# A change to a kernel

A Trainium2 kernel in raw Bass. Each change is traced through the code before it is run; then its result is given, and at the end why.

## The inputs

From the reference program:

~~~python
kernel_name = 'mk_cond_resid_d4_seqx_r8_c6db6d'
~~~

The reference program's inputs, by name, type and shape:

~~~text
x: float32 [8, 128, 512]
itok_B_1_7: int32 [8]
itok_Bx16_0_63: int32 [8, 16]
itok_B_207_1644: int32 [8]
itok_B_0_2: int32 [8]
pos_BxS: int32 [8, 128]
itok_B_0_7: int32 [8]
mask_BxS_bf1: bool [8, 128]
L0_cond_weight: float32 [512, 512]
L0_cond_bias: float32 [512]
L0_cond_lora_a_weights: float32 [8, 16, 512]
L0_cond_lora_b_weights: float32 [8, 512, 16]
L0_cond_scaling_factors: float32 [8]
L1_cond_Wq: float32 [4096, 512]
L1_cond_Wk: float32 [1024, 512]
L1_cond_Wv: float32 [1024, 512]
L1_cond_Wo: float32 [512, 4096]
L1_cond_q_norm_w: float32 [128]
L1_cond_k_norm_w: float32 [128]
L1_cond_k_cache: float32 [64, 32, 8, 128]
L1_cond_v_cache: float32 [64, 32, 8, 128]
L2_cond_W: float32 [512, 512]
L2_cond_lora_A: float32 [5, 512, 32]
L2_cond_lora_B_w: float32 [512, 32]
L3_cond_wq: float32 [512, 4096]
L3_cond_wk: float32 [512, 1024]
L3_cond_wv: float32 [512, 1024]
L3_cond_wo: float32 [4096, 512]
L3_cond_aq: float32 [8, 512, 16]
L3_cond_bq: float32 [8, 16, 4096]
L3_cond_ak: float32 [8, 512, 16]
L3_cond_bk: float32 [8, 16, 1024]
L3_cond_av: float32 [8, 512, 16]
L3_cond_bv: float32 [8, 16, 1024]
L3_cond_ao: float32 [8, 4096, 16]
L3_cond_bo: float32 [8, 16, 512]
~~~

## The kernel

This version passes the check below. Parts that the changes do not touch are left out, as marked.

~~~python
from contextlib import ExitStack
import numpy as np
import concourse.bass as bass
from concourse import mybir
F32 = mybir.dt.float32
F32R = mybir.dt.float32r
BF16 = mybir.dt.bfloat16
I32 = mybir.dt.int32
U8 = mybir.dt.uint8
ALU = mybir.AluOpType
ACT = mybir.ActivationFunctionType
AX = mybir.AxisListType
B, S, DM = 8, 128, 512
P = 128
CH = DM // P
HD = 128
G, HG = 8, 4
HALF = HD // 2
QW = HG * HD
KVW = 2 * HD
# ... lines 21 to 25 left out
STEPS = G * B
RANK0, RANK2, RANK3 = 16, 32, 16
OW = DM + RANK3
OH = OW // 2
BLOCK = 2 * RANK3
# ... lines 31 to 42 left out
class DenseSems:
    def __init__(self, sem, layer):
# ... lines 45 to 52 left out
        self.sum_done = sem(layer + "_sum_done")
        self.x_added = sem(layer + "_x_added")
class AttnSems:
    def __init__(self, sem, layer):
        self.wqkv_in = sem(layer + "_wqkv_in")
        self.wo_in = sem(layer + "_wo_in")
        self.wqkv_hi = sem(layer + "_wqkv_hi")
        self.wq_split = sem(layer + "_wq_split")
        self.wkv_split = sem(layer + "_wkv_split")
        self.wo_hi = sem(layer + "_wo_hi")
        self.wo_split = sem(layer + "_wo_split")
# ... lines 64 to 69 left out
        self.qk_hi = sem(layer + "_qk_hi")
        self.qk_lo = sem(layer + "_qk_lo")
# ... lines 72 to 75 left out
        self.q_done = sem(layer + "_q_done")
        self.kv_done = sem(layer + "_kv_done")
# ... lines 78 to 96 left out
        self.tables = sem(layer + "_tables")
# ... lines 98 to 101 left out
        self.hi, self.lo = hi, lo
    def __getitem__(self, key):
        return Pair(self.hi[key], self.lo[key])
def build(nc, d, out):
    ctx = ExitStack()
    with ctx:
# ... lines 108 to 117 left out
        wqkv = pair("wqkv", [P, CH, QW + KVW])
        wo_ao = pair("wo", [P, CH, OW])
        wo, ao = wo_ao[:, :, 0:DM], wo_ao[:, :, DM:OW]
        wqkv_st = sb("wqkv_st", [P, CH, QW + KVW])
        wo_st = sb("wo_st", [P, CH, DM])
# ... lines 123 to 152 left out
        a3 = [qT[:, 0:CH * 2 * BLOCK], oT[:, 0:CH * 2 * BLOCK]]
# ... lines 154 to 156 left out
        lora_scale = sb("lora_scale", [RANK0, B])
# ... lines 158 to 177 left out
        tp = [ps("tp0"), ps("tp1")]
        pq = ps("pq")
        pkv = ps("pkv")
# ... lines 181 to 193 left out
        a_hi, a_split = sem("a_hi"), sem("a_split")
        masks1_made, masks3_made = sem("masks1_made"), sem("masks3_made")
        a3_hi, a3_split, low3_done, low3_hi, low3_lo = (sem(n) for n in (
# ... lines 197 to 205 left out
        D0, A1, D2, A3 = DenseSems(sem, "d0"), AttnSems(sem, "a1"), DenseSems(sem, "d2"), AttnSems(sem, "a3")
# ... lines 207 to 220 left out
        def cnt(g, b, k, c=0):
            return g * (k * B) + (k * b + c)
        def steps(eng, step):
            step(0, 0)
            with eng.Fori(0, G - 1) as g:
                for b in range(1, B + 1):
                    step(g, b)
            for b in range(1, B):
                step(G - 1, b)
        def is_last(g, b):
            return isinstance(g, int) and g * B + b == STEPS - 1
        def next_group(g):
            return not isinstance(g, int) or g < G - 1
        block = ctx.enter_context(nc.Block())
        @block.sync
        def _(sp):
            sp.dma_start(ids[:], d["ids"]).then_inc(ids_in, 16)
            sp.dma_start(wo_st[:], d["w0"]).then_inc(D0.w_in, 16)
# ... lines 239 to 241 left out
            def load_a(src, b, rank):
                sp.dma_start(lora_a[:, b % 2, :, 0:rank], src).then_inc(a_in[b % 2], 16)
            for b in range(2):
                load_a(d["a0"][ids0[b]], b, RANK0)
                sp.dma_start(lora_b[b][0:RANK0], d["b0"][ids0[b]]).then_inc(b_in[b], 16)
# ... lines 247 to 256 left out
            sp.dma_start(wqkv_st[:], d["wqkv1"][0]).then_inc(A1.wqkv_in, 16)
            for b in range(2, B):
                sp.wait_ge(a_split, b - 1)
                load_a(d["a0"][ids0[b]], b, RANK0)
                sp.wait_ge(D0.sum_done, b - 1)
                sp.dma_start(lora_b[b % 2][0:RANK0], d["b0"][ids0[b]]).then_inc(b_in[b % 2], 16)
            sp.wait_ge(D0.w_split, CH)
            sp.dma_start(wo_st[:], d["wo1"][0]).then_inc(A1.wo_in, 16)
            sp.wait_ge(masks1_made, 1)
            def load_kv(g, b):
# ... lines 267 to 269 left out
                if not (isinstance(g, int) and g * B + b < 2):
                    sp.wait_ge(A1.vc_lo, cnt(g, b - 2, 1, 1))
                for j in range(NPP):
                    sp.dma_start(kv_st[PSIZE * (j % PPC):PSIZE * (j % PPC + 1), b % 2, j // PPC, :],
# ... lines 274 to 281 stand in the diff
            for b in range(B):
                load_kv(0, b)
                load_weights(A1, d["wqkv1"], d["wo1"], 0, b)
            with sp.Fori(1, G - 1) as g:
                for b in range(B):
                    load_kv(g, b)
                    load_weights(A1, d["wqkv1"], d["wo1"], g, b)
            for b in range(B):
                load_kv(G - 1, b)
            ids2 = load_ids(nc, sp, ids[0:1, B:2 * B], B, 4)
            for b in range(2):
                load_a(d["a2"][ids2[b]], b, RANK2)
            sp.wait_ge(A1.wq_split, CH * G)
            sp.dma_start(wqkv_st[:], d["wqkv3"][0]).then_inc(A3.wqkv_in, 16)
            sp.wait_ge(A1.wo_split, CH * G)
            sp.dma_start(wo_st[:], d["w2"]).then_inc(D2.w_in, 16)
            sp.wait_ge(A1.out_done, STEPS)
            sp.dma_start(lora_b[0][0:RANK2], d["b2"]).then_inc(b_in[0], 16)
            for b in range(2, B):
                sp.wait_ge(a_split, B + b - 1)
                load_a(d["a2"][ids2[b]], b, RANK2)
            sp.wait_ge(D2.w_split, CH)
            sp.dma_start(wo_st[:], d["wo3"][0]).then_inc(A3.wo_in, 16)
            ids3 = load_ids(nc, sp, ids[0:1, 2 * B:3 * B], B, 7)
            for b in range(B):
                if b < 2:
                    sp.wait_ge(a_split, 2 * B + b - 1)
                else:
                    sp.wait_ge(a3_split, b - 1)
                load_a(d["a3"][ids3[b]], b, 3 * RANK3)
            sp.wait_ge(b_zeroed, 1)
            def load_b(g, b):
                row, group = b % B, g + b // B
                used = not (isinstance(g, int) and g * B + b < 2)
                t, who = b % 2, ids3[row]
                if used:
                    sp.wait_ge(b_lo, cnt(g, b - 2, 1, 1))
                for name, rank0, lo, hi in (("bq3", 0, 0, QW), ("bk3", 0, QW, QW + HD),
                                            ("bv3", RANK3, QW + HD, QW + KVW)):
                    for part in range(3):
                        at = part * BLOCK + rank0
                        sp.dma_start(b_st[at:at + RANK3, t, lo:hi], d[name][who, group])\
                          .then_inc(A3.kv_in[t], 16)
                if used:
                    sp.wait_ge(A3.ao_split, cnt(g, b - 2, 1, 1))
                sp.dma_start(ao_st[:, t, :], d["ao3"][who, group]).then_inc(A3.ao_in[t], 16)
            for b in range(B):
                load_b(0, b)
                load_weights(A3, d["wqkv3"], d["wo3"], 0, b)
            with sp.Fori(1, G - 1) as g:
                for b in range(B):
                    load_b(g, b)
                    load_weights(A3, d["wqkv3"], d["wo3"], g, b)
            for b in range(B):
                load_b(G - 1, b)
            for b in range(B):
                if b < 2:
                    sp.wait_ge(A3.out_done, STEPS)
                else:
                    sp.wait_ge(final_sum, b - 1)
                sp.dma_start(lora_b[b % 2][0:RANK3], d["bo3"][ids3[b]]).then_inc(b_in[b % 2], 16)
# ... lines 343 to 347 left out
        def _(pe):
            def transposes(outs_ins):
# ... lines 350 to 356 stand in the diff
                        pe.wait_ge(D.t_lo, i - 1)
                    if kind == "out":
                        pe.wait_ge(D.x_added, b + 1)
                    transposes([(tp[i % 2][:, c * S:(c + 1) * S], x[:, b, c * P:(c + 1) * P])
                                for c in range(CH)]).then_inc(D.t_done, 1)
                before()
                flip("in", 0)
                for b in range(B):
                    if b + 1 < B:
                        if D is D0 and b == 1:
                            pe.wait_ge(x_in[1], 16)
                        flip("in", b + 1)
                    pe.wait_ge(D.t_lo, dense_at["in", b] + 1)
                    pe.wait_ge(a_split, B * (D is D2) + b + 1)
                    if b >= 1:
                        pe.wait_ge(D.low_sb, b)
                    low_rank(pkv, a_split_of(b % 2, rank), rank, b).then_inc(D.low_done, 1)
                    if b == 0:
                        pe.wait_ge(D.w_split, CH)
                    if b >= 2:
                        pe.wait_ge(D.x_added, b - 1)
                    for c in range(CH):
                        mm = sc[b % 2][:, 0:DM]
                        nc.tensor.matmul(mm, xT.hi[:, c, b], wo.hi[:, c], start=(c == 0), stop=False)
                        nc.tensor.matmul(mm, xT.hi[:, c, b], wo.lo[:, c], start=False, stop=False)
                        nc.tensor.matmul(mm, xT.lo[:, c, b], wo.hi[:, c], start=False, stop=False)
                    if b >= 1:
                        flip("out", b - 1)
                    pe.wait_ge(D.low_sb, b + 1)
# ... lines 386 to 391 stand in the diff
                    last = three(bank[0:rank, 0:S], a[:, c * rank:(c + 1) * rank],
                                 xT[:, c, b], c == 0, c == CH - 1)
                return last
            def attention(A, cached):
                nch = CC + 1 if cached else 1
                o_ps, kT_ps = (o_ps1, kT_ps1) if cached else (o_ps3, kT_ps3)
                def flip_cached(g, b):
                    pe.wait_ge(A.kv_in[b % 2], g * (16 * NPP * B // 2) + 16 * NPP * (b // 2 + 1))
                    transposes([(kcT_ps[:, c * P:(c + 1) * P], kv_st[:, b % 2, c, 0:HD])
                                for c in range(CC)]).then_inc(A.kc_t, 1)
                def flip_qk(g, b):
                    pe.wait_ge(A.roped_done, cnt(g, b, 1, 1) if cached else cnt(g, b, 2, 2))
                    if not cached:
                        pe.wait_ge(A.v_hi, cnt(g, b, 1, 1))
                    transposes([(kT_ps, roped[:, QW:QW + HD])]).then_inc(A.qk_t, 1)
                    transposes([(qT_ps[:, h * P:(h + 1) * P], roped[:, h * HD:(h + 1) * HD])
                                for h in range(HG)]).then_inc(A.qk_t, 1)
                def project_kv(g, b):
                    row = b % B
                    bank = pkv if cached else tp[1]
                    if not (isinstance(g, int) and g * B + b < 3) and cached:
                        pe.wait_ge(A.x_added, cnt(g, b, 1, -2))
                    if not (isinstance(g, int) and g * B + b < 1) and not cached:
                        pe.wait_ge(A.v_hi, cnt(g, b, 1))
                    for c in range(CH):
                        if row == 0:
                            pe.wait_ge(A.wkv_split, g * CH + CH * (b // B) + c + 1)
                        last = three(bank[:, 0:KVW], xT[:, c, row], wqkv[:, c, QW:QW + KVW], c == 0,
                                     cached and c == CH - 1)
                    if not cached:
                        last = nc.tensor.matmul(bank[:, 0:KVW], low_kv[:, row, :], b_kv[b % 2],
                                                start=False, stop=True)
                    last.then_inc(A.kv_done, 1)
                def project_q(g, b):
                    row = b % B
                    if cached and not (isinstance(g, int) and g * B + b < 2):
                        pe.wait_ge(A.o_lo, cnt(g, b, 1, -1))
                    for c in range(CH):
                        if row == 0:
                            pe.wait_ge(A.wq_split, g * CH + CH * (b // B) + c + 1)
                        last = three(pq[:], xT[:, c, row], wqkv[:, c, 0:QW], c == 0,
                                     cached and c == CH - 1)
                    if not cached:
                        pe.wait_ge(b_lo, cnt(g, b, 1, 1))
                        last = nc.tensor.matmul(pq[:], low_q[:, row, :], b_q[b % 2],
                                                start=False, stop=True)
                    last.then_inc(A.q_done, 1)
# ... lines 439 to 456 left out
                def project_out(g, b, heads):
# ... lines 458 to 469 left out
                    for h in heads:
                        o = oT[:, h * HD:(h + 1) * HD]
                        if b % B == 0:
                            pe.wait_ge(A.wo_split, g * CH + CH * (b // B) + h + 1)
# ... lines 474 to 490 left out
                def times_v(g, b, c):
# ... lines 492 to 495 left out
                        if cached:
                            pe.wait_ge(A.vc_lo, cnt(g, b, 1, 1))
# ... lines 498 to 510 stand in the diff
                    pe.wait_ge(A.kc_lo, cnt(g, b, 1, 1))
                    scores(g, b, [0, 1])
                    if not last:
                        project_kv(g, b + 1)
                    scores(g, b, [2, 3])
                    if not last:
                        project_q(g, b + 1)
                        pe.wait_ge(A.masked, cnt(g, b, HG, HG))
                        flip_cached(g, b + 1)
                    if not first:
                        project_out(g, b - 1, [0, 1, 2])
# ... lines 522 to 533 left out
                def step3(g, b):
                    first, last = isinstance(g, int) and g * B + b == 0, is_last(g, b)
                    pe.wait_ge(A.qk_lo, cnt(g, b, 2, 2))
                    scores(g, b, range(HG))
                    if not last:
                        project_q(g, b + 1)
                        project_kv(g, b + 1)
                    if not first:
                        project_out(g, b - 1, [0, 1])
                    pe.wait_ge(A.norm_done, cnt(g, b, 1, 1))
                    flip_p(g, b, 0)
                    if not last:
                        flip_qk(g, b + 1)
# ... lines 547 to 576 stand in the diff
                    pe.wait_ge(final_low, b - 1)
                nc.tensor.matmul(tp[b % 2][0:RANK3, 0:S], o_low[:, b, :], ident[:], start=True,
                                 stop=True, is_transpose=True).then_inc(final_t, 1)
            for b in range(B):
# ... lines 581 to 584 left out
                nc.tensor.matmul(sc[b % 2][:, 0:DM], o_lowT[:, b, :], lora_b[b % 2][0:RANK3],
                                 start=True, stop=True).then_inc(final_sum, 1)
        @block.scalar
# ... lines 588 to 594 stand in the diff
                    copy(xT.hi[:, :, b, :], tp[i % 2][:].rearrange("p (c s) -> p c s", c=CH))\
                        .then_inc(D.t_hi, 1)
                hi("in", 0)
                for b in range(B):
                    if b + 1 < B:
                        hi("in", b + 1)
                    if D is D0 and b == 0:
                        act.wait_ge(const_in, 16 * (6 + B))
                    act.wait_ge(D.low_done, b + 1)
                    if b >= 2:
                        act.wait_ge(D.sum_done, b - 1)
                    copy(low[0:rank, b % 2, :], pkv[0:rank, 0:S], scale=scale_of(b))\
                        .then_inc(D.low_sb, 1)
                    if b >= 1:
# ... lines 609 to 614 stand in the diff
                nc.scalar.activation(scratch[:, 0:2 * DM], scratch[:, 3 * DM:5 * DM], ACT.Sin)\
                    .then_inc(A.tables, 1)
                nc.scalar.activation(recip[:, 0:1], neg_half[:, 0:1], ACT.Exp)
            def attention(A, cached):
                nch = CC + 1 if cached else 1
                o_ps, kT_ps = (o_ps1, kT_ps1) if cached else (o_ps3, kT_ps3)
                def keys_hi(g, b):
                    act.wait_ge(A.kc_t, cnt(g, b, 1, 1))
                    copy(kT.hi[:, 0:CACHE], kcT_ps).then_inc(A.kc_hi, 1)
                def values_hi(g, b):
                    act.wait_ge(A.kv_in[b % 2], g * (16 * NPP * B // 2) + 16 * NPP * (b // 2 + 1))
                    copy(v.hi[:, b % 2, 0:CC, :], kv_st[:, b % 2, :, HD:KVW]).then_inc(A.vc_hi, 1)
                def take_kv(g, b):
                    if not (isinstance(g, int) and g * B + b == 0):
                        act.wait_ge(A.v_lo, cnt(g, b, 1))
                    act.wait_ge(A.kv_done, cnt(g, b, 1, 1))
                    bank = pkv if cached else tp[1]
                    copy(qkv[:, QW:QW + KVW], bank[:, 0:KVW]).then_inc(A.kv_sb, 1)
                    copy(v.hi[:, b % 2, CC, :], bank[:, HD:KVW]).then_inc(A.v_hi, 1)
                def take_q(g, b):
                    act.wait_ge(A.q_done, cnt(g, b, 1, 1))
                    copy(qkv[:, 0:QW], pq[:]).then_inc(A.q_sb, 1)
                def b_hi_of(g, b):
                    act.wait_ge(A.kv_in[b % 2], g * (BIN * B // 2) + BIN * (b // 2 + 1))
                    copy(b_q[b % 2], b_st[:, b % 2, 0:QW]).then_inc(b_hi, 1)
                    copy(b_kv[b % 2], b_st[:, b % 2, QW:QW + KVW]).then_inc(b_hi, 1)
                def qk_hi(g, b):
                    act.wait_ge(A.qk_t, cnt(g, b, 2, 1))
                    copy(kT.hi[:, CACHE:CACHE + S], kT_ps).then_inc(A.qk_hi, 1)
                    act.wait_ge(A.qk_t, cnt(g, b, 2, 2))
                    copy(qT.hi[:], qT_ps).then_inc(A.qk_hi, 1)
                def p_hi(g, b, c):
                    act.wait_ge(A.p_t, cnt(g, b, nch, c + 1))
                    copy(pT.hi[:, c % 3, :], pT_ps[c]).then_inc(A.p_hi, 1)
                def o_hi(g, b):
                    act.wait_ge(A.pv_done, cnt(g, b, nch, nch))
                    copy(oT.hi[:], o_ps).then_inc(A.o_hi, 1)
# ... lines 652 to 655 left out
                                         accum_out=denom[:, h:h + 1]).then_inc(A.exp_done, 1)
                def norm(g, b, h):
# ... lines 658 to 675 stand in the diff
                    exp(g, b, 1)
                    if not last:
                        take_kv(g, b + 1)
                    norm(g, b, 0)
# ... lines 680 to 688 stand in the diff
                    for c in range(nch):
                        p_hi(g, b, c)
                        if c == 2 and not last:
                            values_hi(g, b + 1)
# ... lines 693 to 718 stand in the diff
                for low_x, i in ((low_kv, 0), (low_q, 1)):
# ... lines 720 to 726 stand in the diff
        @block.vector
        def _(dve):
            vec = nc.vector
            count = [0]
            scored = dve.alloc_register("scored")
# ... lines 732 to 735 left out
            def split(src, dst, hi_sem, lo_sem, i):
                vec.tensor_copy(dst.hi, src).then_inc(hi_sem, 1)
                dve.wait_ge(hi_sem, i + 1)
                vec.tensor_tensor(dst.lo, src, dst.hi.bitcast(F32), ALU.subtract).then_inc(lo_sem, 1)
            def split_a(b, rank, before, arrived):
                dve.wait_ge(a_in[b % 2], arrived)
                src = lora_a[:, b % 2, :, 0:rank]
                dst = a_split_of(b % 2, rank)
                by_chunk = lambda t: t.rearrange("p (c r) -> p c r", c=CH)
                vec.tensor_copy(by_chunk(dst.hi), src).then_inc(a_hi, 1)
# ... lines 746 to 752 stand in the diff
                    split(wo_st[:, c], wo[:, c], D.w_hi, D.w_split, c)
                def lo(kind, b):
                    i = dense_at[kind, b]
                    dve.wait_ge(D.t_hi, i + 1)
                    vec.tensor_tensor(xT.lo[:, :, b, :], tp[i % 2][:].rearrange("p (c s) -> p c s", c=CH),
                                      xT.hi[:, :, b, :].bitcast(F32), ALU.subtract).then_inc(D.t_lo, 1)
                lo("in", 0)
                for b in range(B):
                    if b + 1 < B:
                        if b >= 1:
                            dve.wait_ge(D.low_done, b)
                        split_a(b + 1, rank, B * (D is D2), a_count(D, b + 1))
                        lo("in", b + 1)
                    if b >= 1:
                        lo("out", b - 1)
                    if with_bias:
                        dve.wait_ge(const_in, 16 * (6 + B))
                        link(vec.tensor_tensor(x[:, b, :], x[:, b, :], bias_bc, ALU.add))
                    dve.wait_ge(D.sum_done, b + 1)
# ... lines 772 to 777 stand in the diff
                link(vec.tensor_tensor(ang.rearrange("p (b e) -> p b e", b=B),
                                       pos.rearrange("p (b o) -> p b o", o=1).to_broadcast([P, B, HALF]),
# ... lines 780 to 785 left out
            def reduced(arg, quarter, A):
                link(vec.tensor_tensor(arg, ang, part, ALU.subtract))
# ... lines 788 to 792 left out
                vec.tensor_scalar(arg, arg, SIN_MAX, -SIN_MAX, ALU.min, ALU.max).then_inc(A.tables, 1)
# ... lines 794 to 800 left out
            def first_split(A):
                def between(b):
                    if b == 3:
                        dve.wait_ge(A.wqkv_in, 16)
                    if 3 <= b < 3 + CH:
                        c = b - 3
                        vec.tensor_copy(wqkv.hi[:, c], wqkv_st[:, c]).then_inc(A.wqkv_hi, 1)
                        dve.wait_ge(A.wqkv_hi, c + 1)
                        parts = [(QW, QW + KVW, A.wkv_split), (0, QW, A.wq_split)]
                        for lo, hi, done in parts if A is A1 else parts[::-1]:
                            vec.tensor_tensor(wqkv.lo[:, c, lo:hi], wqkv_st[:, c, lo:hi],
                                              wqkv.hi[:, c, lo:hi].bitcast(F32), ALU.subtract)\
                               .then_inc(done, 1)
                return between
# ... lines 815 to 823 stand in the diff
                       .then_inc(lo_sem, 1)
                def keys_lo(g, b):
                    lo(kT[:, 0:CACHE], kcT_ps, A.kc_hi, cnt(g, b, 1, 1), A.kc_lo)
                def qk_lo(g, b):
                    lo(kT[:, CACHE:CACHE + S], kT_ps, A.qk_hi, cnt(g, b, 2, 1), A.qk_lo)
                    lo(qT[:], qT_ps, A.qk_hi, cnt(g, b, 2, 2), A.qk_lo)
# ... lines 830 to 833 left out
                def norm_sums(g, b):
                    dve.wait_ge(A.kv_sb, cnt(g, b, 1, 1))
                    dve.wait_ge(A.q_sb, cnt(g, b, 1, 1))
                    for h in range(HG + 1):
                        part = qkv[:, h * HD:(h + 1) * HD]
                        vec.tensor_tensor_reduce(
                            out=squares[:, h * HD:(h + 1) * HD], in0=part, in1=part, scale=1.0 / HD,
                            scalar=0.0, op0=ALU.mult, op1=ALU.add, accum_out=sumsq[:, h:h + 1])\
                           .then_inc(A.summed, 1)
                def rope(g, b):
# ... lines 844 to 850 left out
                    if cached:
                        dve.wait_ge(A.summed, cnt(g, b, HG + 1, HG + 1))
                        product(rope_a, 0, 0, cos_q, 0, HD, HG)
                        product(rope_a, 0, QW, cos_k, 0, HD, 1).then_inc(A.rope_parts, 1)
                    else:
# ... lines 856 to 863 left out
                        product(rope_a, 0, QW, cos_q, 0, HD, 1).then_inc(A.rope_parts, 1)
                        dve.wait_ge(A.rope_parts, cnt(g, b, 2, 2))
                        dve.wait_ge(A.rope_b, cnt(g, b, 2, 2))
                        vec.tensor_tensor(roped[:, QW:QW + HD], rope_a[:, QW:QW + HD],
                                          rope_b[:, QW:QW + HD], ALU.add).then_inc(A.roped_done, 1)
                def add_x(g, b):
                    dve.wait_ge(A.out_done, cnt(g, b, 1, 1))
                    row = b % B
                    if cached:
                        last = vec.tensor_tensor(x[:, row, :], x[:, row, :], pkv[:], ALU.add)
                    else:
                        vec.tensor_tensor(x[:, row, 0:OH], x[:, row, 0:OH], pkv[:, 0:OH], ALU.add)
                        vec.tensor_tensor(x[:, row, OH:DM], x[:, row, OH:DM],
                                          out2_ps[:, 0:DM - OH], ALU.add)
                        last = vec.tensor_tensor(o_low[:, row, :], o_low[:, row, :],
                                                 out2_ps[:, DM - OH:OH], ALU.add)
                    last.then_inc(A.x_added, 1)
                def split_ao(g, b):
                    t = b % 2
                    dve.wait_ge(A.ao_in[t], g * (16 * B // 2) + 16 * (b // 2 + 1))
                    src = ao_st[:, t, :].rearrange("p (h r) -> p h r", r=RANK3)
                    vec.tensor_copy(ao.hi, src).then_inc(ao_hi, 1)
                    dve.wait_ge(ao_hi, cnt(g, b, 1, 1))
                    vec.tensor_tensor(ao.lo, src, ao.hi.bitcast(F32), ALU.subtract)\
                       .then_inc(A.ao_split, 1)
                def wo_hi(g, b):
                    dve.wait_ge(A.wo_in, g * 16 + 32)
# ... lines 891 to 907 stand in the diff
                        dve.reg_add(scored, scored, 1)
                    else:
# ... lines 910 to 920 left out
                def step1(g, b):
# ... lines 922 to 947 left out
                def step3(g, b):
# ... lines 949 to 956 left out
                    vec.reciprocal(recip[:], denom[:]).then_inc(A.recip_done, 1)
                    dve.wait_ge(A.recip_done, cnt(g, b, 1, 1))
# ... lines 959 to 966 stand in the diff
                    if not last:
                        qk_lo(g, b + 1)
                    if not first:
                        add_x(g, b - 1)
                    split_ao(g, b)
# ... lines 972 to 979 stand in the diff
                    dve.wait_ge(numbers_made, 2)
                    vec.tensor_copy(small_f[:, 0:2 * B], small_i[:])
# ... lines 982 to 990 left out
                    for r in range(B):
                        ins = vec.tensor_scalar(mask1[:, r, 0:CACHE], key_f, small_f[:, r:r + 1], NEG1,
# ... lines 993 to 1000 stand in the diff
                    vec.tensor_copy(mask3, attn_u8[:].rearrange("p (b k) -> p b k", b=B))\
                       .then_inc(masks3_made, 1)
                    vec.memset(o_low, 0.0)
                    vec.memset(lora_a[:, :, :, 3 * RANK3:2 * BLOCK], 0.0)
                    dve.wait_ge(A1.vc_lo, STEPS)
                    vec.memset(b_st, 0.0).then_inc(b_zeroed, 1)
                arguments(A3, small_f[:, B:2 * B], freqs[:, 1, :], b)
# ... lines 1008 to 1013 left out
            def split_a3(b):
                dve.wait_ge(a_in[b % 2], a3_count(b))
                if b >= 2:
                    dve.wait_ge(low3_done, b - 1)
                src, dst = lora_a[:, b % 2], a3[b % 2]
# ... lines 1019 to 1021 left out
                vec.tensor_tensor(by_chunk(dst.lo), src, by_chunk(dst.hi).bitcast(F32), ALU.subtract)\
                   .then_inc(a3_split, 1)
            split_a3(0)
# ... lines 1025 to 1038 stand in the diff
                   .then_inc(x_final, 1)
        @block.gpsimd
        def _(pool):
            gp = nc.gpsimd
            def tables(A, normed):
                by_row = lambda t: t.rearrange("p (b e) -> p b e", b=B)
                pool.wait_ge(A.tables, 3)
# ... lines 1046 to 1059 left out
                ins.then_inc(A.tables, 1)
            def attention(A, cached):
                def split_values(g, b):
                    pool.wait_ge(A.vc_hi, cnt(g, b, 1, 1))
                    dst = v[:, b % 2, 0:CC, :]
                    gp.tensor_tensor(dst.lo, kv_st[:, b % 2, :, HD:KVW], dst.hi.bitcast(F32),
                                     ALU.subtract).then_inc(A.vc_lo, 1)
                def split_v(g, b):
                    pool.wait_ge(A.v_hi, cnt(g, b, 1, 1))
                    dst = v[:, b % 2, CC, :]
                    gp.tensor_tensor(dst.lo, qkv[:, QW + HD:QW + KVW], dst.hi.bitcast(F32),
                                     ALU.subtract).then_inc(A.v_lo, 1)
                def rope(g, b):
# ... lines 1073 to 1109 left out
                def split_b(g, b, done, value):
                    pool.wait_ge(done, value)
                    pool.wait_ge(b_hi, cnt(g, b, 2, 2))
                    for dst, lo, hi in ((b_q[b % 2], 0, QW), (b_kv[b % 2], QW, QW + KVW)):
                        last = gp.tensor_tensor(dst[2 * BLOCK:STACK], b_st[2 * BLOCK:STACK, b % 2, lo:hi],
                                                dst[2 * BLOCK:STACK].bitcast(F32), ALU.subtract)
                    last.then_inc(b_lo, 1)
                    pool.wait_ge(b_lo, cnt(g, b, 1, 1))
                pool.wait_ge(A.tables, 4)
# ... lines 1119 to 1123 left out
                def step(g, b):
# ... lines 1125 to 1127 left out
                    split = not cached and not (isinstance(g, int) and g * B + b + 2 >= STEPS)
                    if split and not late:
                        split_b(g, b + 2, A.v_lo, cnt(g, b, 1, 2))
                    if b == B:
                        for c in range(CH):
                            pool.wait_ge(A.wo_hi, g * CH + CH + c + 1)
                            gp.tensor_tensor(wo.lo[:, c], wo_st[:, c], wo.hi[:, c].bitcast(F32),
# ... lines 1135 to 1141 stand in the diff
                                                 wqkv.hi[:, c, lo:hi].bitcast(F32), ALU.subtract)\
# ... lines 1143 to 1149 stand in the diff
            gp.memset(ident[:], 0.0).then_inc(ident_made, 1)
            gp.memset(eps[:], EPS).then_inc(pool_step, 1)
# ... lines 1152 to 1158 left out
            tables(A1, True)
# ... lines 1160 to 1165 left out
def load_ids(nc, eng, src, n, most):
    _, values = nc.values_load_multi_w_load_instructions(
# ... lines 1168 to 1171 left out
def kernel(**inputs):
# ... lines 1173 to 1179 left out
    def qkv_groups(wq, wk, wv):
        parts = [w.reshape(CH, P, G, -1).transpose(2, 1, 0, 3) for w in (wq, wk, wv)]
        return np.concatenate(parts, axis=3)
# ... lines 1183 to 1231 left out
~~~

## The check

Each version is built for the chip and then run in the instruction-level simulator with its race detector on. The run must end, and the outputs must be finite and agree with the reference within bounds. A version can fail by a data race, a semaphore race, a deadlock, NaN or inf, wrong values, a read of memory that it has not written, or a refusal by the build. The simulator fills memory that was never written with NaN and refuses most reads of bytes that still belong to an earlier tile.

## Change 1, to the kernel above

~~~diff
--- before.py
+++ after.py
@@ -274,8 +274,11 @@
                                  d["kv"][pages[j], group]).then_inc(A1.kv_in[b % 2], 16)
             def load_weights(A, wqkv_d, wo_d, g, row):
                 if row == 3:
-                    sp.wait_ge(A.wq_split if A is A1 else A.wkv_split, g * CH + CH)
-                    sp.dma_start(wqkv_st[:], wqkv_d[g + 1]).then_inc(A.wqkv_in, 16)
+                    sp.wait_ge(A.wq_split, g * CH + CH)
+                    sp.dma_start(wqkv_st[:, :, 0:QW], wqkv_d[g + 1][:, :, 0:QW]).then_inc(A.wqkv_in, 16)
+                    sp.wait_ge(A.wkv_split, g * CH + CH)
+                    sp.dma_start(wqkv_st[:, :, QW:QW + KVW], wqkv_d[g + 1][:, :, QW:QW + KVW])\
+                      .then_inc(A.wqkv_in, 16)
                 if row == 5:
                     sp.wait_ge(A.wo_split, g * CH + CH)
                     sp.dma_start(wo_st[:], wo_d[g + 1]).then_inc(A.wo_in, 16)
@@ -350,7 +353,7 @@
                 for o, i in outs_ins:
                     last = nc.tensor.matmul(o, i, ident[:], start=True, stop=True, is_transpose=True)
                 return last
-            def dense(D, rank, before):
+            def dense(D, rank, before, during=None):
                 def flip(kind, b):
                     i = dense_at[kind, b]
                     if i >= 2:
@@ -386,6 +389,8 @@
                     pe.wait_ge(b_in[b % 2 if D is D0 else 0], b_count(D, b))
                     nc.tensor.matmul(mm, low[0:rank, b % 2, :], lora_b[b % 2 if D is D0 else 0][0:rank],
                                      start=False, stop=True).then_inc(D.sum_done, 1)
+                if during:
+                    during()
                 flip("out", B - 1)
             def low_rank(bank, a, rank, b):
                 for c in range(CH):
@@ -498,13 +503,13 @@
                     pe.wait_ge(A.p_lo, cnt(g, b, nch, c + 1))
                     three(o_ps, v[:, b % 2, c if cached else CC], pT[:, c % 3], c == 0,
                           c == nch - 1).then_inc(A.pv_done, 1)
-                if cached:
-                    flip_cached(0, 0)
-                    project_kv(0, 0)
-                project_q(0, 0)
-                if not cached:
-                    project_kv(0, 0)
-                flip_qk(0, 0)
+                def start():
+                    if cached:
+                        flip_cached(0, 0)
+                        project_kv(0, 0)
+                    project_q(0, 0)
+                    if not cached:
+                        project_kv(0, 0)
                 def step1(g, b):
                     first, last = isinstance(g, int) and g * B + b == 0, is_last(g, b)
                     pe.wait_ge(A.qk_lo, cnt(g, b, 2, 2))
@@ -547,30 +552,42 @@
                     if not first:
                         project_out(g, b - 1, [2, 3])
                     times_v(g, b, 0)
-                steps(pe, step1 if cached else step3)
-                project_out(G - 1, B - 1, range(HG))
+                def run():
+                    flip_qk(0, 0)
+                    steps(pe, step1 if cached else step3)
+                    project_out(G - 1, B - 1, range(HG))
+                return start, run
             def before0():
                 pe.wait_ge(ident_made, 2)
                 pe.wait_ge(x_in[0], 16)
             def before2():
                 pe.wait_ge(A1.x_added, STEPS)
-            dense(D0, RANK0, before0)
+            start1, run1 = attention(A1, True)
+            start3, run3 = attention(A3, False)
+            dense(D0, RANK0, before0, start1)
             pe.wait_ge(D0.t_lo, 2 * B)
             pe.wait_ge(D0.x_added, B)
             pe.wait_ge(D0.low_sb, B)
-            attention(A1, True)
+            run1()
             dense(D2, RANK2, before2)
             pe.wait_ge(D2.t_lo, 2 * B)
             pe.wait_ge(D2.x_added, B)
             pe.wait_ge(D2.low_sb, B)
-            for b in range(B):
+            def low3(b):
                 if b >= 2:
                     pe.wait_ge(low3_lo, 2 * b - 2)
                 pe.wait_ge(a3_split, b + 1)
-                low_rank((pkv, pq)[b % 2], a3[b % 2], 2 * BLOCK, b).then_inc(low3_done, 1)
+                low_rank((pkv, tp[0])[b % 2], a3[b % 2], 2 * BLOCK, b).then_inc(low3_done, 1)
+            low3(0)
+            low3(1)
+            pe.wait_ge(low3_lo, 2)
+            pe.wait_ge(low3_hi, 4)
+            start3()
+            for b in range(2, B):
+                low3(b)
             pe.wait_ge(low3_lo, 2 * B)
             pe.wait_ge(low3_hi, 4 * B)
-            attention(A3, False)
+            run3()
             pe.wait_ge(A3.x_added, STEPS)
             for b in range(B):
                 if b >= 2:
@@ -588,7 +605,7 @@
         def _(act):
             def copy(o, i, **kw):
                 return nc.scalar.activation(o, i, ACT.Copy, **kw)
-            def dense(D, rank, scale_of, A):
+            def dense(D, rank, scale_of, A, during=None):
                 def hi(kind, b):
                     i = dense_at[kind, b]
                     act.wait_ge(D.t_done, i + 1)
@@ -609,6 +626,8 @@
                         hi("out", b - 1)
                     if b == 6:
                         sines(A)
+                if during:
+                    during()
                 hi("out", B - 1)
             def sines(A):
                 act.wait_ge(A.tables, 2)
@@ -658,18 +677,16 @@
                     act.wait_ge(A.recip_done, cnt(g, b, HG, h + 1))
                     copy(probs[:, h, :], probs[:, h, :], scale=recip[:, h:h + 1])\
                         .then_inc(A.norm_done, 1)
-                if cached:
-                    keys_hi(0, 0)
-                    values_hi(0, 0)
-                    act.wait_ge(A.tables, 4)
-                    take_kv(0, 0)
-                else:
-                    b_hi_of(0, 0)
-                take_q(0, 0)
-                if not cached:
-                    take_kv(0, 0)
-                    b_hi_of(0, 1)
-                qk_hi(0, 0)
+                def start():
+                    if cached:
+                        keys_hi(0, 0)
+                        values_hi(0, 0)
+                        act.wait_ge(A.tables, 4)
+                        act.wait_ge(D0.sum_done, B)
+                        take_kv(0, 0)
+                    take_q(0, 0)
+                    if not cached:
+                        take_kv(0, 0)
                 def step1(g, b):
                     last = is_last(g, b)
                     exp(g, b, 0)
@@ -680,9 +697,9 @@
                     exp(g, b, 2)
                     norm(g, b, 1)
                     exp(g, b, 3)
+                    if not last:
+                        take_q(g, b + 1)
                     norm(g, b, 2)
-                    if not last:
-                        take_q(g, b + 1)
                     norm(g, b, 3)
                     if not last:
                         keys_hi(g, b + 1)
@@ -693,26 +710,43 @@
                     if not last:
                         qk_hi(g, b + 1)
                     o_hi(g, b)
+                def weights_hi(g, chunks):
+                    for c in chunks:
+                        copy(wqkv.hi[:, c], wqkv_st[:, c]).then_inc(A.wqkv_hi, 1)
                 def step3(g, b):
                     last = is_last(g, b)
+                    swap = b == 6 and next_group(g)
                     for h in range(HG):
                         exp(g, b, h)
                     if not last:
                         take_q(g, b + 1)
                         take_kv(g, b + 1)
+                    if swap:
+                        act.wait_ge(A.wqkv_in, g * 32 + 48)
+                        weights_hi(g, [0])
                     p_hi(g, b, 0)
+                    if swap:
+                        weights_hi(g, [1])
                     if not last:
                         qk_hi(g, b + 1)
+                    if swap:
+                        weights_hi(g, [2, 3])
                     if not (isinstance(g, int) and g * B + b + 2 >= STEPS):
                         b_hi_of(g, b + 2)
                     o_hi(g, b)
-                steps(act, step1 if cached else step3)
-            dense(D0, RANK0, lambda b: lora_scale[:, b:b + 1], A1)
-            attention(A1, True)
+                def run():
+                    qk_hi(0, 0)
+                    steps(act, step1 if cached else step3)
+                return start, run, b_hi_of
+            start1, run1, _ = attention(A1, True)
+            start3, run3, b_hi_of = attention(A3, False)
+            dense(D0, RANK0, lambda b: lora_scale[:, b:b + 1], A1, start1)
+            run1()
             dense(D2, RANK2, lambda b: LORA_SCALING2, A3)
+            b_hi_of(0, 0)
             for b in range(B):
                 act.wait_ge(low3_done, b + 1)
-                bank = (pkv, pq)[b % 2]
+                bank = (pkv, tp[0])[b % 2]
                 for low_x, i in ((low_kv, 0), (low_q, 1)):
                     at = slice(i * BLOCK, (i + 1) * BLOCK)
                     copy(low_x[at, b, :], bank[at, 0:S]).then_inc(low3_hi, 1)
@@ -720,7 +754,10 @@
                     act.wait_ge(low3_hi, 4 * b + i + 1)
                     copy(low_x[2 * BLOCK:STACK, b, :], low_x[i * BLOCK:(i + 1) * BLOCK, b, :].bitcast(F32))\
                         .then_inc(low3_hi, 1)
-            attention(A3, False)
+                if b == 1:
+                    start3()
+            b_hi_of(0, 1)
+            run3()
             for b in range(B):
                 act.wait_ge(final_t, b + 1)
                 copy(o_lowT[:, b, :], tp[b % 2][0:RANK3, 0:S]).then_inc(final_low, 1)
@@ -746,7 +783,7 @@
                 dve.wait_ge(a_hi, before + b + 1)
                 vec.tensor_tensor(by_chunk(dst.lo), src, by_chunk(dst.hi).bitcast(F32), ALU.subtract)\
                    .then_inc(a_split, 1)
-            def dense(D, rank, with_bias, between):
+            def dense(D, rank, with_bias, between, during=None):
                 split_a(0, rank, B * (D is D2), a_count(D, 0))
                 dve.wait_ge(D.w_in, 16)
                 for c in range(CH):
@@ -772,6 +809,8 @@
                     vec.tensor_tensor(x[:, b, :], x[:, b, :], sc[b % 2][:, 0:DM], ALU.add)\
                         .then_inc(D.x_added, 1)
                     between(b)
+                if during:
+                    during()
                 lo("out", B - 1)
             ang, turns, part, arg_s, arg_c = (scratch[:, i * DM:(i + 1) * DM] for i in range(5))
             def angles(pos, freq):
@@ -815,9 +854,6 @@
             def attention(A, cached):
                 nch = CC + 1 if cached else 1
                 o_ps, kT_ps = (o_ps1, kT_ps1) if cached else (o_ps3, kT_ps3)
-                dve.wait_ge(A.wo_in, 16)
-                for c in range(CH):
-                    split(wo_st[:, c], wo[:, c], A.wo_hi, A.wo_split, c)
                 def lo(dst, src, hi_sem, value, lo_sem):
                     dve.wait_ge(hi_sem, value)
                     vec.tensor_tensor(dst.lo, src, dst.hi.bitcast(F32), ALU.subtract)\
@@ -891,17 +927,22 @@
                     for c in range(CH):
                         vec.tensor_copy(wo.hi[:, c], wo_st[:, c]).then_inc(A.wo_hi, 1)
                 def wqkv_hi(g, b):
-                    dve.wait_ge(A.wqkv_in, g * 16 + 32)
-                    dve.wait_ge(A.q_done if cached else A.kv_done, cnt(g, B, 1))
+                    dve.wait_ge(A.wqkv_in, g * 32 + 48)
+                    dve.wait_ge(A.q_done, cnt(g, B, 1))
                     for c in range(CH):
                         vec.tensor_copy(wqkv.hi[:, c], wqkv_st[:, c]).then_inc(A.wqkv_hi, 1)
-                dve.wait_ge(A.tables, 4)
-                dve.reg_mov(scored, HG + 1 if cached else 2)
-                if cached:
-                    keys_lo(0, 0)
-                    norm_sums(0, 0)
-                rope(0, 0)
-                qk_lo(0, 0)
+                def wkv_lo(g, b):
+                    for c in range(CH):
+                        dve.wait_ge(A.wqkv_hi, g * CH + CH + c + 1)
+                        vec.tensor_tensor(wqkv.lo[:, c, QW:], wqkv_st[:, c, QW:],
+                                          wqkv.hi[:, c, QW:].bitcast(F32), ALU.subtract)\
+                           .then_inc(A.wkv_split, 1)
+                def start():
+                    dve.wait_ge(A.tables, 4)
+                    if cached:
+                        keys_lo(0, 0)
+                        norm_sums(0, 0)
+                    rope(0, 0)
                 def wait_scores(g, b, h):
                     if not isinstance(g, int):
                         dve.wait_ge(A.score_done, scored)
@@ -959,8 +1000,6 @@
                     p = probs[:, :, 0:S]
                     vec.tensor_tensor(p, p, recip[:].rearrange("p (h o) -> p h o", o=1)
                                       .to_broadcast([P, HG, S]), ALU.mult).then_inc(A.norm_done, 1)
-                    if b == 6 and next_group(g):
-                        wqkv_hi(g, b)
                     if not last:
                         rope(g, b + 1)
                     p_lo(g, b, 0)
@@ -972,8 +1011,17 @@
                     if b == B:
                         wo_hi(g, b)
                     o_lo(g, b)
-                steps(dve, step1 if cached else step3)
-                add_x(G - 1, B - 1)
+                    if b == 6 and next_group(g):
+                        wkv_lo(g, b)
+                def run():
+                    dve.reg_mov(scored, HG + 1 if cached else 2)
+                    qk_lo(0, 0)
+                    dve.wait_ge(A.wo_in, 16)
+                    for c in range(CH):
+                        split(wo_st[:, c], wo[:, c], A.wo_hi, A.wo_split, c)
+                    steps(dve, step1 if cached else step3)
+                    add_x(G - 1, B - 1)
+                return start, run
             def between0(b):
                 first_split(A1)(b)
                 if b == 0:
@@ -993,8 +1041,10 @@
                                                 ALU.is_ge, ALU.mult)
                     ins.then_inc(masks1_made, 1)
                 arguments(A1, small_f[:, 2 * B:3 * B], freqs[:, 0, :], b)
-            dense(D0, RANK0, True, between0)
-            attention(A1, True)
+            start1, run1 = attention(A1, True)
+            start3, run3 = attention(A3, False)
+            dense(D0, RANK0, True, between0, start1)
+            run1()
             def between2(b):
                 first_split(A3)(b)
                 if b == 0:
@@ -1025,14 +1075,16 @@
             for b in range(B):
                 if b + 1 < B:
                     split_a3(b + 1)
-                bank = (pkv, pq)[b % 2]
+                bank = (pkv, tp[0])[b % 2]
                 for low_x, src, block in ((low_kv, 0, 1), (low_q, 1, 0)):
                     dve.wait_ge(low3_hi, 4 * b + src + 1)
                     at = slice(src * BLOCK, (src + 1) * BLOCK)
                     vec.tensor_tensor(low_x[block * BLOCK:(block + 1) * BLOCK, b, :], bank[at, 0:S],
                                       low_x[at, b, :].bitcast(F32), ALU.subtract).then_inc(low3_lo, 1)
+                if b == 1:
+                    start3()
             dve.wait_ge(low3_hi, 4 * B)
-            attention(A3, False)
+            run3()
             for b in range(B):
                 dve.wait_ge(final_sum, b + 1)
                 vec.tensor_tensor(x[:, b, :], x[:, b, :], sc[b % 2][:, 0:DM], ALU.add)\
@@ -1135,7 +1187,7 @@
                                              ALU.subtract).then_inc(A.wo_split, 1)
                     if b == 6 and next_group(g):
                         parts = [(QW, QW + KVW, A.wkv_split), (0, QW, A.wq_split)]
-                        for lo, hi, done in parts if cached else parts[::-1]:
+                        for lo, hi, done in parts if cached else parts[1:]:
                             for c in range(CH):
                                 pool.wait_ge(A.wqkv_hi, g * CH + CH + c + 1)
                                 gp.tensor_tensor(wqkv.lo[:, c, lo:hi], wqkv_st[:, c, lo:hi],
@@ -1143,7 +1195,7 @@
                                   .then_inc(done, 1)
                     if split and late:
                         if next_group(g):
-                            split_b(g, b + 2, A.wkv_split, g * CH + 2 * CH)
+                            split_b(g, b + 2, A.wq_split, g * CH + 2 * CH)
                         else:
                             split_b(g, b + 2, A.v_lo, cnt(g, b, 1, 2))
                 steps(pool, step)
~~~

### Trace

1. The diff, hunk by hunk.
   - SP `load_weights`: the `wqkv_st` load becomes a Q part and a KV part, each +16 on `A.wqkv_in`, behind `wq_split` and `wkv_split`.
   - PE `dense` gains `during`. `attention` returns `start` (first transposes and projections; banks `pkv`, `pq`, `tp[1]`, `kcT_ps`) and `run`.
   - PE top level: `start1` runs inside D0. `low3` uses `(pkv, tp[0])`, and `start3` sits after `low3(1)`.
   - ACT: `start`/`run`, a new wait on `D0.sum_done`, `take_q` moved earlier in `step1`, and `weights_hi` in `step3`. `b_hi_of(0, 0)` now precedes the low3 loop, `start3()` comes at b == 1, and `b_hi_of(0, 1)` follows the loop.
   - DVE: the `wo` split moves into `run`, `wkv_lo` is new, the `wqkv_in` value is `g * 32 + 48`, and `start3()` comes at b == 1 of low3.
   - Pool: in A3 only the Q part of `wqkv.lo` stays, and the late `split_b` waits on `wq_split`.

2. Weight load counts. The first load gives 16 and each later group gives 32. Group 0's reload ends at 48, which is `g * 32 + 48` at g = 0. At g = 3 the total is 16 + 4·32 = 144 = 3·32 + 48. For the last swap, g = 6, it is 240 on both sides. Could a partial count pass, with two DMAs on one semaphore? The Trainium skill's DMA page warns that shared counts mislead at intermediate values. Here the wait asks for the sum of both, so both have landed.

3. A3 weight swap. Does ACT overwrite `wqkv.hi` while PE reads it? At b = 6, ACT has run `take_q(g, 7)` and `take_kv(g, 7)`, which wait for `q_done` and `kv_done` of row 7, the group's last projections. The old reads are complete. `wkv_lo` on DVE and the Q split on Pool each wait `wqkv_hi >= g*4 + 4 + c + 1`. They write disjoint columns. PE waits on both split semaphores per chunk at row 0. SP's KV load waits for DVE's `wkv_split`, and its Q load for Pool's `wq_split`. Each part of the staging buffer is closed by its own wait.

4. Late `split_b`. Pool's last act in the A3 swap now increments `wq_split` to g·4 + 8, the value `split_b` awaits. `b_hi` for b + 2 comes from ACT after `weights_hi`, with no loop back. This order closes.

5. D0 with `start1`. Is `xT` row 0 the finished output? PE's `flip("out", 6)` waits `D.t_lo` at i − 1; out row 0 came many flips before, so its lo part is written. `pkv`: PE waited `D.low_sb` 8 in trip b = 7, so ACT has read the last low result. The bank behind `kcT_ps` is in left-out lines, so whether it meets DVE's pending read of `sc[1]` cannot be settled from the printed code.

6. A3 preamble on ACT. The new order is:
   `dense(D2, ...)`, then `b_hi_of(0, 0)`, then `for b in range(B): act.wait_ge(low3_done, b + 1)` with the copies that increment `low3_hi`.
   `b_hi_of(0, 0)` opens with `act.wait_ge(A.kv_in[b % 2], g * (BIN * B // 2) + BIN * (b // 2 + 1))`, that is `A3.kv_in[0] >= BIN`. Who raises `A3.kv_in[0]`? Only `load_b` on SP, in the nine loads of `bq3`, `bk3` and `bv3`. Can SP reach `load_b(0, 0)` while ACT stands here?

7. SP before `load_b`. The printed loop is
   `for b in range(B): if b < 2: sp.wait_ge(a_split, 2 * B + b - 1) else: sp.wait_ge(a3_split, b - 1)`, followed by `load_a`. All eight trips precede `sp.wait_ge(b_zeroed, 1)` and `load_b(0, 0)`.
   - b = 0, 1: satisfied by D2's splits.
   - b = 2: `a3_split >= 1`.
   - b = 3: `a3_split >= 2`.
   - b = 4: `a3_split >= 3`.
   - b = 7: `a3_split >= 6`.

8. DVE's supply of `a3_split`. `split_a3(0)` raises it to 1. Trip b = 0 calls `split_a3(1)`, raising it to 2. Neither waits for `low3_done`, since that wait needs b >= 2. Then the same trip reaches `dve.wait_ge(low3_hi, 4 * b + src + 1)` with block (`low_kv`, 0): `low3_hi >= 1`. `split_a3(2)`, which would give 3, is in trip b = 1, behind this wait. `low3_hi` is incremented only by ACT's copies inside the low3 loop, which follow `b_hi_of(0, 0)` in ACT's program.

9. Can another engine break the circle? PE runs `low3(0)` and `low3(1)` once `a3_split` is 1 and 2, raising `low3_done` to 2. It then waits `low3_lo >= 2`, which DVE gives only after `low3_hi`. `low3_done` does not help ACT, which has not reached its loop. Pool increments none of `a3_split`, `low3_hi` or `A3.kv_in` in the printed code. `b_zeroed` is raised in DVE's D2 section and would not block SP, but SP never gets that far.
   The cycle is:
   - ACT waits for `A3.kv_in[0]` from SP.
   - SP at b = 4 waits for `a3_split` 3 from DVE.
   - DVE waits for `low3_hi` 1 from ACT.

10. Was the circle present before the change? The old ACT ran all eight low3 trips first and called `b_hi_of(0, 0)` in A3's prologue. DVE then advanced trip by trip, `a3_split` reached 8, and SP passed its loop and loaded `b_st` before ACT needed it. The moved call makes the circle. `start3` has a related need: it sits after trip 1, and PE's `project_q(0, 0)` in it waits for `b_lo`. That place is never reached.

11. Weighing. The swap counts, split ordering and row 0 inputs close. The `kcT_ps` bank remains a possible but unproven hazard. The circle of step 9 rests entirely on printed waits, does not depend on timing, and stops four engines on every schedule. The forecast is that the run hangs at the start of A3's low-rank phase.

Verdict before the run: it deadlocks (chance of passing: 3 in 100).

### Result

The version deadlocked.

~~~text
DeadlockException: Deadlock detected!
simulate(): machine quiescent with 21 timeline(s) still parked — deadlock:
  core 0 I-11755: parked on SemWait { wait: SyncWait { sync_type: semaphore, id: 119, ant_name: Some("low3_hi"), wait_mode: sem_ge_imm, wait_value: Some(1), wait_reg: None }, receive_overhead_ns: 7 }
  core 0 I-12981: parked on SemWait { wait: SyncWait { sync_type: semaphore, id: 122, ant_name: Some("b_hi"), wait_mode: sem_ge_imm, wait_value: Some(2), wait_reg: None }, receive_overhead_ns: 35 }
  core 0 I-13667: parked on SemWait { wait: SyncWait { sync_type: semaphore, id: 117, ant_name: Some("a3_split"), wait_mode: sem_ge_imm, wait_value: Some(3), wait_reg: None }, receive_overhead_ns: 0 }
  core 0 I-7151: parked on SemWait { wait: SyncWait { sync_type: semaphore, id: 120, ant_name: Some("low3_lo"), wait_mode: sem_ge_imm, wait_value: Some(2), wait_reg: None }, receive_overhead_ns: 12 }
  core 0 I-9742: parked on SemWait { wait: SyncWait { sync_type: semaphore, id: 238, ant_name: Some("a3_kv_in0"), wait_mode: sem_ge_imm, wait_value: Some(144), wait_reg: None }, receive_overhead_ns: 8 }
[cut]
~~~

## Trying a fix

Step 9's circle: `low3_hi` 1 is DVE, `a3_split` 3 SP, `a3_kv_in0` 144 ACT; `low3_lo` 2 (PE) and `b_hi` 2 (Pool) follow. `start3` also needs `b_lo`, so SP must load early. Row 1's copy moves too: Pool's left-out prologue likely wants it.

~~~diff
--- before.py
+++ after.py
@@ -307,5 +307,5 @@
             sp.dma_start(wo_st[:], d["wo3"][0]).then_inc(A3.wo_in, 16)
             ids3 = load_ids(nc, sp, ids[0:1, 2 * B:3 * B], B, 7)
-            for b in range(B):
+            def load_a3(b):
                 if b < 2:
                     sp.wait_ge(a_split, 2 * B + b - 1)
@@ -313,4 +313,6 @@
                     sp.wait_ge(a3_split, b - 1)
                 load_a(d["a3"][ids3[b]], b, 3 * RANK3)
+            for b in range(4):
+                load_a3(b)
             sp.wait_ge(b_zeroed, 1)
             def load_b(g, b):
@@ -329,6 +331,11 @@
                     sp.wait_ge(A3.ao_split, cnt(g, b - 2, 1, 1))
                 sp.dma_start(ao_st[:, t, :], d["ao3"][who, group]).then_inc(A3.ao_in[t], 16)
+            for b in range(2):
+                load_b(0, b)
+            for b in range(4, B):
+                load_a3(b)
             for b in range(B):
-                load_b(0, b)
+                if b >= 2:
+                    load_b(0, b)
                 load_weights(A3, d["wqkv3"], d["wo3"], 0, b)
             with sp.Fori(1, G - 1) as g:
@@ -757,5 +764,5 @@
                 if b == 1:
                     start3()
-            b_hi_of(0, 1)
+                    b_hi_of(0, 1)
             run3()
             for b in range(B):
~~~

SP needs only `a3_split` 2 before `load_b(0, 0)` and `load_b(0, 1)`, and DVE gives 2 before its first `low3_hi` wait. ACT, Pool and then `start3` can proceed; per-semaphore counts stay the same. The risks are left-out aliases of `ao_st`, `b_q` or `b_kv`, the order of Pool's prologue, and a race in the later A3 weight swap that the hang hid. A pass is more likely than not. Chance of passing: 66 in 100.

The patched version passed the check.

The run confirms that the circle is gone and no second fault shows; the patched version was not run on a chip. It cures the fault and keeps `start3`. Moving row 1's load and copy guesses at Pool's left-out lines, is not proven needed, and orders ACT's trips 2 to 7 behind that load. The forecast's "needs only `a3_split` 2" holds for that semaphore alone: SP also waits for `a_split` and `b_zeroed`, which DVE raises before its first `low3_hi` wait.

## Why change 1 failed

The deciding rule comes from the code: each engine's waits are met in program order, so a wait whose producer lies behind the waiter's own later work can never be met. ACT's place for `b_hi_of(0, 0)` after all eight low3 trips protected these lines before the change. The Trainium skill's page on debugging hangs names an unsatisfiable set of waits as a cause, so a chip would hang too.

The trace in hindsight. The forecast was right. Steps 6 to 9 decided it. Step 11 is false in "stops four engines": five are parked, since Pool also waits. Step 10 noted the need of `b_lo` inside `start3`, which is why moving the ACT call alone would not do: by the code (not run), SP at b = 6 would need `a3_split` 5 from DVE's trip 3, which needs the copies of ACT's trip 2, and those lie behind ACT's `start3` and its wait for `q_done`. Step 5 left the bank behind `kcT_ps` open because it rested on left-out lines. The patched version keeps that placement and passes the check, which settles nothing about the chip.

To carry over. When a wait is moved earlier in its engine's program, follow its producer's queue back through every wait in front of it, and check that none needs, directly or through other engines, work that the waiting engine does only after the moved wait.
